# A change to a kernel

A Trainium2 kernel in raw Bass. Each change is traced through the code before it is run; then its result is given, and at the end why.

## The inputs

From the reference program:

~~~python
kernel_name = 'mk_flamingo_gated_d2_seqx_r4_0a4cf0'
~~~

The reference program's inputs, by name, type and shape:

~~~text
x: float32 [2, 1024, 256]
ctx_1024: float32 [2, 77, 256]
mask_BxS2_bf0: bool [2, 77]
g_xattn: float32 [2]
g_ffn: float32 [2]
L0_xattn_Wq: float32 [256, 256]
L0_xattn_bq: float32 [256]
L0_xattn_Wk: float32 [256, 256]
L0_xattn_bk: float32 [256]
L0_xattn_Wv: float32 [256, 256]
L0_xattn_bv: float32 [256]
L0_ffn_w_gate: float32 [768, 256]
L0_ffn_w_up: float32 [768, 256]
L0_ffn_w_down: float32 [256, 768]
L1_xattn_Wq: float32 [256, 256]
L1_xattn_bq: float32 [256]
L1_xattn_Wk: float32 [256, 256]
L1_xattn_bk: float32 [256]
L1_xattn_Wv: float32 [256, 256]
L1_xattn_bv: float32 [256]
L1_xattn_Wo: float32 [256, 256]
L1_xattn_bo: float32 [256]
L1_xattn_logit_scale: float32 [16]
L1_xattn_bias_table: float32 [257, 16]
L1_ffn_w_red: float32 [256, 16]
L1_ffn_wg: float32 [8, 16]
L1_ffn_W1: float32 [8, 256, 512]
L1_ffn_b1: float32 [8, 512]
L1_ffn_W2: float32 [8, 512, 256]
L1_ffn_b2: float32 [8, 256]
~~~

## The kernel

This version passes the check below. Parts that the changes do not touch are left out, as marked.

~~~python
import numpy as np
import concourse.bass as bass
from concourse import mybir
from contextlib import ExitStack
F32 = mybir.dt.float32
BF16 = mybir.dt.bfloat16
I16 = mybir.dt.int16
U16 = mybir.dt.uint16
I32 = mybir.dt.int32
U8 = mybir.dt.uint8
ALU = mybir.AluOpType
ACT = mybir.ActivationFunctionType
AX = mybir.AxisListType
ds = bass.ds
P = 128
NB, S, D = 2, 1024, 256
NT = NB * S // P
TB = S // P
KEYS = 77
CH = D // P
H, HD = 16, 16
HK = H * KEYS
HQ = 4
HQK = HQ * KEYS
NQ = H // HQ
VE = HD + 1
F = 768
FJ = F // P
BLK = 32
QB = 512
NQB = NB * S // QB
E, HID, G = 8, 512, 16
HJ = HID // P
NS = NT + E - 1
MAXD = 128
NEAR = 2
EXT = NEAR * P + KEYS - 1
ROW = D + 4
NMR, RSTD, COEF, IDC = D, D + 1, D + 2, D + 3
EPS = 1e-5
MAGIC = 1.5 * 2.0 ** 23
QMAX = 32767.0
TINY = 1e-12
NEG = -(2.0 ** 126)
NOWHERE = 1 << 20
class Signals:
    def __init__(self, sem):
# ... lines 48 to 60 left out
        self.consts = sem("consts")
# ... lines 62 to 142 left out
        self.mv_c = sem("mv_c")
        self.rstd_c = sem("rstd_c")
# ... lines 145 to 147 left out
        self.near_sb = sem("near_sb")
# ... lines 149 to 161 left out
        self.x3_done = sem("x3_done")
        self.mv_d = sem("mv_d")
        self.rstd_d = sem("rstd_d")
        self.y_d = sem("y_d")
        self.y4T_ps = sem("y4T_ps")
        self.y4T_sb = sem("y4T_sb")
        self.lg_ps = sem("lg_ps")
        self.lg_sb = sem("lg_sb")
        self.lx_sb = sem("lx_sb")
        self.ex_sb = sem("ex_sb")
        self.oh_sb = sem("oh_sb")
        self.cnt_ps = sem("cnt_ps")
        self.pos_sb = sem("pos_sb")
        self.scattered = sem("scattered")
        self.rows_in0 = sem("rows_in0")
        self.rows_in1 = sem("rows_in1")
        self.ys_sb = sem("ys_sb")
        self.ysT_ps = sem("ysT_ps")
        self.ysT_sb = sem("ysT_sb")
        self.h_ps = sem("h_ps")
        self.hb_sb = sem("hb_sb")
        self.gelu_sb = sem("gelu_sb")
        self.hT_ps = sem("hT_ps")
        self.hT_sb = sem("hT_sb")
        self.eo_ps = sem("eo_ps")
        self.res_sb = sem("res_sb")
        self.rows_out0 = sem("rows_out0")
        self.rows_out1 = sem("rows_out1")
        self.dve_step = sem("dve_step")
        self.act_step = sem("act_step")
        self.pool_step = sem("pool_step")
        self.dve_past = sem("dve_past")
        self.pool_past = sem("pool_past")
class Chain:
    def __init__(self, eng, sem):
        self.eng, self.sem, self.base, self.n = eng, sem, 0, 0
    def mark(self, ins):
        self.n += 1
        ins.then_inc(self.sem, 1)
        return self.base + self.n
    def link(self, ins):
        self.eng.wait_ge(self.sem, self.mark(ins))
    def enter(self, i, per):
        self.done, self.per = self.base + self.n, per
        self.base, self.n = self.done + i * per, 0
    def leave(self, times):
        assert self.n == self.per, (self.n, self.per)
        self.base, self.n = self.done + times * self.per, 0
def flamingo_kernel(nc, a, out):
    ctx = ExitStack()
    with ctx:
        def sb(name, shape, dt=F32):
            return ctx.enter_context(nc.sbuf_tensor(name, shape, dt))
        def sem(name):
            return ctx.enter_context(nc.semaphore(name))
        bank = [ctx.enter_context(nc.psum_tensor(f"bank{i}", [P, 512], F32)) for i in range(8)]
        pb = [b[:, :] for b in bank]
        rows_d = nc.dram_tensor("sorted_rows", [NS * P, ROW], F32).ap()
        ext_d = nc.dram_tensor("bias_by_distance", [H, EXT], F32).ap()
        X = sb("x_rows", [P, NT, ROW])
        XI = X[:, :, :].bitcast(I32)
        YT = sb("yT", [P, CH, NB * S])
        BIGG = sb("big_g", [P, FJ * NB * S])
        BIGU = sb("big_u", [P, FJ * NB * S])
        TMP = sb("tmp", [P, 6144])
        FW = sb("ffn_w", [P, 4608])
        GT = BIGG[:, :].rearrange("p (j n) -> p j n", j=FJ)
        UT_ = BIGU[:, :].rearrange("p (j n) -> p j n", j=FJ)
        def part(reg, off, shape, dt=F32):
            n = int(np.prod(shape[1:]))
            words = n if dt in (F32, I32) else n // 2
            v = reg[0:shape[0], off:off + words]
            if dt != F32:
                v = v.bitcast(dt)
            if len(shape) == 3:
                v = v.rearrange("p (a b) -> p a b", a=shape[1])
            if len(shape) == 4:
                v = v.rearrange("p (a b c) -> p a b c", a=shape[1], b=shape[2])
            return v
        ident = sb("ident", [P, P])
# ... lines 242 to 244 left out
        before = sb("before", [P, P], BF16)
        headof = sb("headof", [P, 8])
        expand = part(BIGU, 10880, [H, D])
        mhalf = sb("mhalf", [P, 4])
        half = sb("half", [E, 1])
        ids = sb("ids", [P, NT], I32)
        slot_i = part(BIGG, 4608, [P, NS, E - 1], I32)
        slot = sb("slot", [P, NS, E - 1])
        rank_i = part(BIGG, 4800, [P, E], I32)
# ... lines 254 to 256 left out
        CTX = part(BIGU, 8192, [KEYS, NB, D])
# ... lines 258 to 263 left out
        CTXT = part(BIGU, 8960, [P, CH, NB * KEYS])
# ... lines 265 to 274 left out
        stat = sb("stat", [P, 4, 6])
        mv = sb("mv", [P, 4, 2])
        ve = sb("ve", [P, 4])
        rstd = sb("rstd", [P, 4])
# ... lines 279 to 281 left out
        WN = part(BIGG, 0, [P, 18 * 8, BLK])
        WUT = part(FW, 0, [P, CH, F])
        WGT = part(FW, CH * F, [P, CH, F])
        WDT = part(FW, 2 * CH * F, [P, FJ, D])
# ... lines 286 to 294 left out
        HF = 3 * QB
# ... lines 296 to 316 left out
        KBD = sb("k_blockdiag", [P, NB * CH * 8, KEYS])
# ... lines 318 to 320 left out
        CM = sb("const_rows", [4, NB, HK], BF16)
# ... lines 322 to 326 left out
        BN = part(TMP, 1024, [P, NEAR * 3, HK], BF16)
# ... lines 328 to 335 left out
        WR = part(BIGU, 11136, [P, CH, G])
        WRT = part(BIGU, 11168, [G, D])
# ... lines 338 to 341 left out
        WGNT = sb("wgnT", [G, E])
        GM = sb("gm", [P, CH, E])
        W1 = part(BIGG, 0, [P, E * CH, HID])
        W2 = part(BIGU, 0, [P, E * HJ, D])
        B1 = part(FW, 0, [P, E * HID])
        B2 = part(TMP, 0, [P, E * D])
        y4 = part(BIGG, 8192, [P, 4, D])
        y4T = part(BIGG, 9216, [P, 4, D])
        LG = part(BIGU, 8192, [P, NT, E])
        LX = part(BIGU, 8320, [P, NT, E])
        LM = sb("lm", [P, NT])
        OH = part(BIGU, 8448, [P, NT, E])
        OHB = sb("onehotb", [P, NT, E], BF16)
        TOT = part(BIGU, 8576, [P, NT, E])
        CUM = part(BIGU, 8704, [P, NT + 1, E])
# ... lines 357 to 359 left out
        start128 = sb("start128", [P, E])
        pos_i = sb("pos_i", [P, NT], I32)
        rid = sb("row_ids", [P, 2], I32)
        eslot = sb("eslot", [P, NS])
        ob = part(BIGG, 8704, [P, 2, D])
        EXPS = sb("exp_of_slot", [P, NS], I32)
        YW = YT[:, :, :].rearrange("p a b -> p (a b)")
        rb = part(YW, 0, [P, 2, ROW])
        ys = part(YW, 520, [P, 2, D])
        ysT = part(YW, 1032, [P, 2, D])
        hb = part(YW, 1544, [P, 2, HID])
        hT = part(YW, 2568, [P, 2, HID])
        res = part(BIGG, 8192, [P, 2, D])
        pad = part(BIGG, 4864, [P, ROW])
        s = Signals(sem)
        block = ctx.enter_context(nc.Block())
        @block.sync
        def _(sp):
            def chunks(w):
                return w.rearrange("(c p) n -> p c n", p=P)
            def column(v):
                return v.rearrange("(c p) -> p c", p=P)
            def row(v):
                return v.rearrange("(a n) -> a n", a=1)
# ... lines 384 to 437 left out
            sp.dma_start(W2.rearrange("p (e c) h -> p e c h", e=E),
                         a["L1_ffn_W2"].rearrange("e (c p) h -> p e c h", p=P)).then_inc(s.ld_w2, 16)
            sp.dma_start(B1, row(a["L1_ffn_b1"].rearrange("e h -> (e h)")).to_broadcast([P, E * HID])).then_inc(s.ld_b1, 16)
            sp.wait_ge(s.x3_done, NT)
            sp.dma_start(B2, row(a["L1_ffn_b2"].rearrange("e h -> (e h)")).to_broadcast([P, E * D])).then_inc(s.ld_b2, 16)
            sp.wait_ge(s.scattered, 16 * NT)
            def rows_in(u, t, after):
                if after is not None:
                    sp.wait_ge(s.res_sb, after)
                sp.dma_start(rb[:, u, :], rows_d[ds(t * P, P), :]).then_inc(s.rows_in0 if u == 0 else s.rows_in1, 16)
            rows_in(0, 0, None)
            rows_in(1, 1, None)
            with sp.Fori(1, NS // 2) as i:
                rows_in(0, 2 * i, 2 * i - 1)
                rows_in(1, 2 * i + 1, 2 * i)
            rows_in(0, NS - 1, NS - 2)
        @block.gpsimd
        def _(pool):
            c = Chain(pool, s.pool_step)
# ... lines 457 to 462 left out
            c.link(pool.affine_select(out=flipb[:, :], in_=flipb[:, :], compare_op=ALU.not_equal, fill=1.0,
                                      base=-(P - 1), pattern=[[1, P]], channel_multiplier=1))
            pool.memset(half[:, :], 0.5)
            pool.memset(mhalf[:, :], -0.5).then_inc(s.consts, 1)
            c.link(pool.affine_select(out=headof[:, :], in_=ones[:, 0:8], compare_op=ALU.is_ge, fill=0.0,
                                      base=0, pattern=[[-HD, 8]], channel_multiplier=1))
            c.link(pool.affine_select(out=headof[:, :], in_=headof[:, :], compare_op=ALU.is_ge, fill=0.0,
# ... lines 470 to 485 left out
            def rstds(t, mv_ready, done, per):
                pool.wait_ge(mv_ready, t + 4)
                pool.sem_inc(s.pool_past, 1)
                c.link(pool.tensor_scalar(ve[:, :], mv[:, :, 1], EPS, None, ALU.add))
                pool.tensor_tensor(rstd[:, :], ve[:, :], mhalf[:, :], ALU.pow).then_inc(done, 1)
            with pool.Fori(0, NT // 4) as i:
                c.enter(i, 2)
                rstds(4 * i, s.mv_a, s.rstd_a, 2)
                rstds(4 * i, s.mv_b, s.rstd_b, 2)
            c.leave(NT // 4)
            pool.wait_ge(s.ld_l1, 16 * 14)
            pool.tensor_scalar(keep, keep8[:, :], -1.0, 1.0, ALU.mult, ALU.add).then_inc(s.keep_sb, 1)
            c.link(pool.tensor_scalar(mrow, mrow8[:, :], NEG, None, ALU.mult))
            mrow3 = mrow.rearrange("p (b k) -> p b k", b=NB)
# ... lines 500 to 523 left out
            def all_max(k, ready, done):
                pool.wait_ge(ready, 1)
                pool.partition_all_reduce(sc[:, k + 1:k + 2], sc[:, k:k + 1], P,
                                          bass.bass_isa.ReduceOp.max).then_inc(done, 1)
            all_max(0, s.ax_sb, s.ar_x)
            all_max(2, s.am_g, s.ar_g)
            all_max(4, s.am_z, s.ar_z)
            all_max(6, s.am_u, s.ar_u)
            all_max(8, s.am_p, s.ar_p)
            for n in range(NEAR):
                pool.wait_ge(s.ld_near, 16 * (n + 1))
                for k in range(3):
                    ins = pool.tensor_copy(BN[:, 3 * n + k, :], bstage)
                    if k < 2:
                        c.link(ins)
                        c.link(pool.tensor_tensor(bstage, bstage, BN[:, 3 * n + k, :], ALU.subtract))
                ins.then_inc(s.near_sb, 1)
            with pool.Fori(0, NT // 4) as i:
                c.enter(i, 1)
                rstds(4 * i, s.mv_c, s.rstd_c, 1)
            c.leave(NT // 4)
            with pool.Fori(0, NT // 4) as i:
                c.enter(i, 1)
                rstds(4 * i, s.mv_d, s.rstd_d, 1)
            c.leave(NT // 4)
            pool.wait_ge(s.pads_written, 16)
            pool.wait_ge(s.pos_sb, 1)
            for t in range(NT):
                pool.indirect_dma_start(rows_d, bass.IndirectOffsetOnAxis(pos_i[:, t:t + 1], 0),
                                        X[:, t, :], None).then_inc(s.scattered, 16)
            def rows_out(u, t):
                pool.wait_ge(s.res_sb, t + 1)
                pool.sem_inc(s.pool_past, 1)
                pool.indirect_dma_start(out.rearrange("b s d -> (b s) d"),
                                        bass.IndirectOffsetOnAxis(rid[:, u:u + 1], 0),
                                        res[:, u, :], None, bounds_check=NB * S - 1,
                                        oob_is_err=False).then_inc(s.rows_out0 if u == 0 else s.rows_out1, 16)
            with pool.Fori(0, NS // 2) as i:
                rows_out(0, 2 * i)
# ... lines 563 to 567 left out
        def _(act):
            c = Chain(act, s.act_step)
            def copy(out_, in_, ready, n, done, **k):
                act.wait_ge(ready, n)
                act.activation(out_, in_, ACT.Copy, **k).then_inc(done, 1)
            act.wait_ge(s.ld_l0, 16 * 9)
            act.activation(tg[:, :], gates[:, :], ACT.Tanh).then_inc(s.tg_sb, 1)
            act.wait_ge(s.tg_sb, 1)
            copy(CTXT, pb[0][:, 0:2 * NB * KEYS].rearrange("p (c n) -> p c n", c=CH), s.ctxT_ps, 1, s.ctxT_sb)
# ... lines 577 to 607 left out
            with act.Fori(0, NQB) as q:
                for j in range(FJ):
                    copy(GT[:, j, ds(q * QB, QB)], pb[j], s.gu_ps, FJ * q + j + 1, s.gu_sb)
            act.wait_ge(s.scal_g, 1)
            with act.Fori(0, NQB) as q:
                c.enter(q, 2)
                for h in range(2):
# ... lines 615 to 631 left out
            def ints(q):
                copy(UT_[:, :, ds(q * QB, QB)], GT[:, :, ds(q * QB, QB)], s.tq_p, q + 1, s.no_done, bias=-MAGIC)
# ... lines 634 to 644 left out
            def pair(t):
                for u in range(2):
                    for ci in range(CH):
                        act.wait_ge(s.q_ps, t + u + 1)
                        ins = act.activation(qT[:, u, ci * P:(ci + 1) * P], pb[u][:, ci * P:(ci + 1) * P], ACT.Identity,
                                             bias=bq1[:, ci:ci + 1])
                    ins.then_inc(s.q_sb, 1)
                for k in range(2 * NQ + 2):
                    if k < 2 * NQ:
                        e4 = e_[:, k // NQ, (k % NQ) * HQK:(k % NQ + 1) * HQK]
                        act.wait_ge(s.e_sub, NQ * t + k + 1)
                        act.activation(e4, e4, ACT.Exp).then_inc(s.e_exp, 1)
                    if k >= 2:
                        m = k - 2
                        copy(pT[:, m // NQ, (m % NQ) * 512:(m % NQ + 1) * 512], pb[6 + m % 2][0:KEYS, :],
                             s.pT_ps, NQ * t + m + 1, s.pT_sb)
                        if m == NQ + 1:
                            copy(attT[:, 0, :], pb[0][:, 0:D], s.attT_ps, t + 1, s.attT_sb)
                copy(attT[:, 1, :], pb[1][:, 0:D], s.attT_ps, t + 2, s.attT_sb)
            for b in range(NB):
                pair(b * TB)
                with act.Fori(0, (TB - NEAR) // 2) as i:
                    pair(b * TB + NEAR + 2 * i)
            with act.Fori(0, NT // 4) as i:
                for u in range(4):
                    copy(y4T[:, u, :], pb[u][:, 0:D], s.y4T_ps, 4 * i + u + 1, s.y4T_sb)
            act.wait_ge(s.lx_sb, 1)
            act.activation(LX, LX, ACT.Exp).then_inc(s.ex_sb, 1)
            def expert(u, t, rows):
                act.wait_ge(s.rows_in0 if u == 0 else s.rows_in1, rows)
                act.activation(ys[:, u, :], rb[:, u, 0:D], ACT.Identity, scale=rb[:, u, RSTD:RSTD + 1],
                               bias=rb[:, u, NMR:NMR + 1]).then_inc(s.ys_sb, 1)
            def transposed(u, t):
                copy(ysT[:, u, :], pb[u][:, 0:D], s.ysT_ps, t + 1, s.ysT_sb)
            def gelu(u, t):
                act.wait_ge(s.hb_sb, t + 1)
                act.activation(hb[:, u, :], hb[:, u, :], ACT.Gelu).then_inc(s.gelu_sb, 1)
            with act.Fori(0, NS // 2) as i:
                for u in range(2):
                    expert(u, 2 * i + u, 16 * (i + 1))
                for u in range(2):
                    transposed(u, 2 * i + u)
                for u in range(2):
                    gelu(u, 2 * i + u)
            expert(0, NS - 1, 16 * (NS // 2 + 1))
            transposed(0, NS - 1)
            gelu(0, NS - 1)
        @block.vector
        def _(dve):
            c = Chain(dve, s.dve_step)
            def stats(tiles, ready, after=None):
                if after is not None:
                    dve.wait_ge(*after)
                    dve.sem_inc(s.dve_past, 1)
                marks = [c.mark(dve.bn_stats(stat[:, u, :], x)) for u, x in enumerate(tiles)]
                dve.wait_ge(s.dve_step, marks[3])
                dve.sem_inc(s.dve_past, 1)
                for u in range(4):
                    dve.bn_aggr(mv[:, u, :], stat[:, u, :]).then_inc(ready, 1)
            def normalise(u, y, x):
                return dve.tensor_scalar(y, x, mv[:, u, 0:1], rstd[:, u:u + 1], ALU.subtract, ALU.mult)
            def rows(t):
                return X[:, ds(t, 1), 0:D].rearrange("p a d -> p (a d)")
# ... lines 708 to 745 left out
            def scalar(k, in_, op0, s1, op1=None, s2=None):
                c.link(dve.tensor_scalar(sc[:, k:k + 1], in_, s1, s2, op0, op1 if op1 is not None else ALU.bypass))
# ... lines 748 to 849 left out
            with dve.Fori(0, NT // 4) as i:
# ... lines 851 to 856 left out
                stats([rows(t + u) for u in range(4)], s.mv_c, (s.dve_step, mk))
                dve.wait_ge(s.rstd_c, i + 1)
                for u in range(4):
                    dve.wait_ge(s.y3T_ps, t + u + 1)
                    normalise(u, y3[:, u, :], rows(t + u)).then_inc(s.y_c, 1)
            c.leave(NT // 4)
            def pair(t, i, per):
                c.enter(i, per)
                def head_out(u):
                    dve.wait_ge(s.o_ps, t + u + 1)
                    o = pb[u][:, 0:H * VE].rearrange("p (h d) -> p h d", d=VE)
                    c.link(dve.reciprocal(rd[:, u, :], o[:, :, HD]))
                    dve.tensor_tensor(att[:, u, :].rearrange("p (h d) -> p h d", d=HD), o[:, :, 0:HD],
                                      rd[:, u, :].unsqueeze(2).to_broadcast([P, H, HD]), ALU.mult).then_inc(s.att_sb, 1)
                def residual(u):
                    dve.wait_ge(s.wo_ps, t + u + 1)
                    dve.tensor_tensor(rows(t + u), pb[u][:, 0:D], rows(t + u), ALU.add).then_inc(s.x3_done, 1)
                for k in range(2 * NQ):
                    u, hq = k // NQ, k % NQ
                    if k == NQ + 3:
                        head_out(0)
                    s4 = pb[2 + k % 4][:, 0:HQK].rearrange("p (h k) -> p h k", h=HQ)
                    m4 = mx[:, k % 2, :]
                    dve.wait_ge(s.s_ps, NQ * t + k + 1)
                    c.link(dve.tensor_reduce(m4, s4, AX.X, ALU.max))
                    dve.tensor_tensor(e_[:, u, hq * HQK:(hq + 1) * HQK].rearrange("p (h k) -> p h k", h=HQ), s4,
                                      m4.unsqueeze(2).to_broadcast([P, HQ, KEYS]), ALU.subtract).then_inc(s.e_sub, 1)
                residual(0)
                head_out(1)
                residual(1)
            per = 2 * NQ + 2
            for b in range(NB):
                pair(b * TB, 0, per)
                c.leave(1)
                with dve.Fori(0, (TB - NEAR) // 2) as i:
                    pair(b * TB + NEAR + 2 * i, i, per)
                c.leave((TB - NEAR) // 2)
            with dve.Fori(0, NT // 4) as i:
                c.enter(i, 8)
                t = 4 * i
                stats([rows(t + u) for u in range(4)], s.mv_d, (s.x3_done, t + 4))
                dve.wait_ge(s.rstd_d, i + 1)
                for u in range(4):
                    normalise(u, y4[:, u, :], rows(t + u)).then_inc(s.y_d, 1)
                dve.tensor_copy(X[:, ds(t, 4), RSTD], rstd[:, :])
                dve.scalar_tensor_tensor(X[:, ds(t, 4), NMR], mv[:, :, 0], -1.0, rstd[:, :], ALU.mult, ALU.mult)
                for u in range(4):
                    dve.wait_ge(s.lg_ps, t + u + 1)
                    c.mark(dve.tensor_copy(LG[:, ds(t + u, 1), :].rearrange("p a e -> p (a e)"), pb[4 + u][:, 0:E]))
            c.leave(NT // 4)
            dve.wait_ge(s.dve_step, c.base)
            c.link(dve.tensor_reduce(LM[:, :], LG, AX.X, ALU.max))
            LMB = LM[:, :].unsqueeze(2).to_broadcast([P, NT, E])
            dve.tensor_tensor(LX, LG, LMB, ALU.subtract).then_inc(s.lx_sb, 1)
            c.link(dve.tensor_tensor(OH, LG, LMB, ALU.is_ge))
            c.link(dve.tensor_tensor(OH, OH, rank[:, :].unsqueeze(1).to_broadcast([P, NT, E]), ALU.mult))
# ... lines 913 to 940 left out
            c.link(dve.tensor_reduce(eslot[:, :], slot[:, :, :], AX.X, ALU.add))
            dve.tensor_copy(EXPS[:, :], eslot[:, :]).then_inc(s.slots_sb, 1)
            dve.wait_ge(s.slots_sb, 1)
            dve.wait_ge(s.ld_b1, 16)
            dve.wait_ge(s.ld_b2, 16)
            def bias1(u, t, e):
                dve.wait_ge(s.h_ps, t + 1)
                dve.tensor_tensor(hb[:, u, :], pb[2 + u], B1[:, ds(e * HID, HID)], ALU.add).then_inc(s.hb_sb, 1)
            def hidden(u, t):
                dve.wait_ge(s.hT_ps, t + 1)
                dve.tensor_copy(hT[:, u, :], pb[4 + u]).then_inc(s.hT_sb, 1)
            def result(u, t, e):
                dve.wait_ge(s.eo_ps, t + 1)
                dve.tensor_copy(rid[:, u:u + 1], rb[:, u, IDC:IDC + 1].bitcast(I32))
                c.link(dve.tensor_tensor(ob[:, u, :], pb[6 + u][:, 0:D], B2[:, ds(e * D, D)], ALU.add))
                dve.scalar_tensor_tensor(res[:, u, :], ob[:, u, :], rb[:, u, COEF:COEF + 1], rb[:, u, 0:D],
                                         ALU.mult, ALU.add).then_inc(s.res_sb, 1)
            def experts(us, t, waits):
                es = [dve.value_load(EXPS[0:1, ds(t + u, 1)], min_val=0, max_val=E - 1) for u in us]
                for u in us:
                    bias1(u, t + u, es[u])
                for u in us:
                    hidden(u, t + u)
                for u in us:
                    if waits is not None:
                        dve.wait_ge(s.rows_out0 if u == 0 else s.rows_out1, waits)
                    result(u, t + u, es[u])
            c.enter(0, 2)
            experts((0, 1), 0, None)
            c.leave(1)
            with dve.Fori(1, NS // 2) as i:
                c.enter(i - 1, 2)
                experts((0, 1), 2 * i, 16 * i)
            c.leave(NS // 2 - 1)
            c.enter(0, 1)
            experts((0,), NS - 1, 16 * (NS // 2))
            c.leave(1)
        @block.tensor
        def _(pe):
            def mm(out_, lhsT, rhs, first, last):
                return pe.matmul(out_, lhsT=lhsT, rhs=rhs, start=first, stop=last)
            pe.wait_ge(s.consts, 1)
            pe.wait_ge(s.ld_l0, 16 * 9)
            for ci in range(CH):
# ... lines 985 to 1019 left out
            def transposed(ps, y, done):
                for ci in range(CH):
                    ins = pe.transpose(ps[:, ci * P:(ci + 1) * P], y[:, ci * P:(ci + 1) * P], ident[:, :])
                ins.then_inc(done, 1)
# ... lines 1024 to 1067 left out
            WF = BIGG[:, 0:4608]
# ... lines 1069 to 1096 left out
            def y3_in(q):
                for u in range(4):
                    pe.wait_ge(s.y_c, 4 * q + u + 1)
                    if q:
                        pe.wait_ge(s.y3T_sb, 4 * q + u - 3)
                    transposed(pb[4 + u], y3[:, u, :], s.y3T_ps)
# ... lines 1103 to 1106 left out
                if q:
                    y3_in(q - 1)
            y3_in(NQB - 1)
            def pair(b, t, near):
                for u in range(2):
                    pe.wait_ge(s.y3T_sb, NT)
                    for dj in range(CH):
                        for ci in range(CH):
                            ins = mm(pb[u][:, dj * P:(dj + 1) * P], WQ1[:, ci, dj * P:(dj + 1) * P],
                                     YT[:, ci, ds((t + u) * P, P)], ci == 0, ci == CH - 1)
                    ins.then_inc(s.q_ps, 1)
                def scores(k):
                    u, hq = k // NQ, k % NQ
                    ps = pb[2 + k % 4][:, 0:HQK]
                    cols = slice(hq * HQK, (hq + 1) * HQK)
                    ci, n = hq // 2, (b * CH + hq // 2) * 8 + (hq % 2) * HQ
                    mm(ps, qT[:, u, ci * P:(ci + 1) * P], KBD[:, n:n + HQ, :].rearrange("p h k -> p (h k)"), True, False)
                    if near:
                        for m in range(3):
                            mm(ps, flipb[:, :], BN[:, 3 * u + m, cols], False, False)
                    ins = mm(ps, onesb[0:1 if near else 4, :], CM[0:1 if near else 4, b, cols], False, True)
                    ins.then_inc(s.s_ps, 1)
# ... lines 1129 to 1142 left out
                def project_in(u):
                    pe.wait_ge(s.att_sb, t + u + 1)
                    transposed(pb[u], att[:, u, :], s.attT_ps)
# ... lines 1146 to 1164 left out
                project(1)
                pe.wait_ge(s.x3_done, t + 2)
            pe.wait_ge(s.kbd_sb, 1)
            pe.wait_ge(s.wo_sb, 1)
            pe.wait_ge(s.ld_const, 16 * 7)
            pe.wait_ge(s.near_sb, NEAR)
            for b in range(NB):
                pair(b, b * TB, True)
                with pe.Fori(0, (TB - NEAR) // 2) as i:
                    pair(b, b * TB + NEAR + 2 * i, False)
            with pe.Fori(0, NT // 4) as i:
                for u in range(4):
                    pe.wait_ge(s.y_d, 4 * i + u + 1)
                    transposed(pb[u], y4[:, u, :], s.y4T_ps)
                for u in range(4):
                    pe.wait_ge(s.y4T_sb, 4 * i + u + 1)
                    for ci in range(CH):
                        ins = mm(pb[4 + u][:, 0:E], y4T[:, u, ci * P:(ci + 1) * P], GM[:, ci, :], ci == 0, ci == CH - 1)
                    ins.then_inc(s.lg_ps, 1)
            pe.wait_ge(s.oh_sb, 1)
            oh = OHB[:, :, :].rearrange("p t e -> p (t e)")
            mm(pb[0][:, 0:NT * E], before[:, :], oh, True, True)
            mm(pb[1][:, 0:NT * E], onesb[:, :], oh, True, True).then_inc(s.cnt_ps, 1)
            pe.wait_ge(s.pos_sb, 1)
            pe.wait_ge(s.slots_sb, 1)
            pe.wait_ge(s.ld_w1, 16)
            pe.wait_ge(s.ld_w2, 16)
            def experts(us, t):
                es = [pe.value_load(EXPS[0:1, ds(t + u, 1)], min_val=0, max_val=E - 1) for u in us]
                W1f = W1.rearrange("p n h -> p (n h)")
                W2f = W2.rearrange("p n h -> p (n h)")
                for u in us:
                    pe.wait_ge(s.ys_sb, t + u + 1)
                    transposed(pb[u], ys[:, u, :], s.ysT_ps)
                for u in us:
                    pe.wait_ge(s.ysT_sb, t + u + 1)
                    for ci in range(CH):
                        ins = mm(pb[2 + u], ysT[:, u, ci * P:(ci + 1) * P], W1f[:, ds(es[u] * (CH * HID) + ci * HID, HID)],
                                 ci == 0, ci == CH - 1)
                    ins.then_inc(s.h_ps, 1)
                for u in us:
                    pe.wait_ge(s.gelu_sb, t + u + 1)
                    for j in range(HJ):
                        ins = pe.transpose(pb[4 + u][:, j * P:(j + 1) * P], hb[:, u, j * P:(j + 1) * P], ident[:, :])
                    ins.then_inc(s.hT_ps, 1)
                for u in us:
                    pe.wait_ge(s.hT_sb, t + u + 1)
                    for j in range(HJ):
                        ins = mm(pb[6 + u][:, 0:D], hT[:, u, j * P:(j + 1) * P], W2f[:, ds(es[u] * (HJ * D) + j * D, D)],
                                 j == 0, j == HJ - 1)
                    ins.then_inc(s.eo_ps, 1)
                pe.wait_ge(s.res_sb, t + len(us))
            with pe.Fori(0, NS // 2) as i:
                experts((0, 1), 2 * i)
            experts((0,), NS - 1)
_INS = ["x", "ctx_1024", "mask_BxS2_bf0", "g_xattn", "g_ffn",
        "L0_xattn_Wq", "L0_xattn_bq", "L0_xattn_Wk", "L0_xattn_bk", "L0_xattn_Wv", "L0_xattn_bv",
        "L0_ffn_w_gate", "L0_ffn_w_up", "L0_ffn_w_down",
# ... lines 1223 to 1225 left out
def kernel(**inputs):
# ... lines 1227 to 1230 left out
    for name in _INS:
        v = np.ascontiguousarray(inputs[name])
        arrays[f"in_{name}"] = v
        args[name] = nc.dram_tensor(f"in_{name}", v.shape, mybir.dt.from_np(v.dtype), kind="ExternalInput").ap()
    out = nc.dram_tensor("out_0", (NB, S, D), F32, kind="ExternalOutput").ap()
# ... lines 1236 to 1239 left out
~~~

## The check

Each version is built for the chip and then run in the instruction-level simulator with its race detector on. The run must end, and the outputs must be finite and agree with the reference within bounds. A version can fail by a data race, a semaphore race, a deadlock, NaN or inf, wrong values, a read of memory that it has not written, or a refusal by the build. The simulator fills memory that was never written with NaN and refuses most reads of bytes that still belong to an earlier tile. The race detector takes semaphore waits and drains, with what follows from them, as order. Queue order serves between TensorE's matmuls and transposes, except in the row-tile case below; on another engine it does not order a compute instruction's write after an earlier compute instruction's read, whatever the distance. It also counts as data races, when nothing orders them, two engines on one PSUM bank and 32-partition quadrant, reads included; two matmuls from different row tiles of one tiling mode into one bank and quadrant; and two Pool instructions in which different Q7 cores both read or both write the same 16 partitions, the cores being counted from each operand's start partition. A wait on an engine's compute instruction covers its earlier compute instructions. Most reads of SBUF or PSUM bytes last written under another tensor's name are refused, padding included.

## Change 1, to the kernel above

~~~diff
--- before.py
+++ after.py
@@ -32,6 +32,7 @@
 E, HID, G = 8, 512, 16
 HJ = HID // P
 NS = NT + E - 1
+NP = NS // 2
 MAXD = 128
 NEAR = 2
 EXT = NEAR * P + KEYS - 1
@@ -166,15 +167,13 @@
         self.y4T_ps = sem("y4T_ps")
         self.y4T_sb = sem("y4T_sb")
         self.lg_ps = sem("lg_ps")
-        self.lg_sb = sem("lg_sb")
         self.lx_sb = sem("lx_sb")
         self.ex_sb = sem("ex_sb")
         self.oh_sb = sem("oh_sb")
         self.cnt_ps = sem("cnt_ps")
         self.pos_sb = sem("pos_sb")
         self.scattered = sem("scattered")
-        self.rows_in0 = sem("rows_in0")
-        self.rows_in1 = sem("rows_in1")
+        self.rows_in = sem("rows_in")
         self.ys_sb = sem("ys_sb")
         self.ysT_ps = sem("ysT_ps")
         self.ysT_sb = sem("ysT_sb")
@@ -245,8 +244,9 @@
         before = sb("before", [P, P], BF16)
         headof = sb("headof", [P, 8])
         expand = part(BIGU, 10880, [H, D])
-        mhalf = sb("mhalf", [P, 4])
+        mhalf = sb("mhalf", [P, NT])
         half = sb("half", [E, 1])
+        warm = sb("warm", [1, 1])
         ids = sb("ids", [P, NT], I32)
         slot_i = part(BIGG, 4608, [P, NS, E - 1], I32)
         slot = sb("slot", [P, NS, E - 1])
@@ -360,16 +360,19 @@
         start128 = sb("start128", [P, E])
         pos_i = sb("pos_i", [P, NT], I32)
         rid = sb("row_ids", [P, 2], I32)
+        mv4 = sb("mv4", [P, NT, 2])
+        ve4 = sb("ve4", [P, NT])
+        rstd4 = sb("rstd4", [P, NT])
         eslot = sb("eslot", [P, NS])
-        ob = part(BIGG, 8704, [P, 2, D])
         EXPS = sb("exp_of_slot", [P, NS], I32)
         YW = YT[:, :, :].rearrange("p a b -> p (a b)")
-        rb = part(YW, 0, [P, 2, ROW])
-        ys = part(YW, 520, [P, 2, D])
-        ysT = part(YW, 1032, [P, 2, D])
-        hb = part(YW, 1544, [P, 2, HID])
-        hT = part(YW, 2568, [P, 2, HID])
-        res = part(BIGG, 8192, [P, 2, D])
+        rb = [part(BIGG, 8192, [P, NP + 1, ROW]), part(BIGU, 8192, [P, NP, ROW])]
+        ys = part(YW, 0, [P, 2, D])
+        ysT = part(YW, 512, [P, 2, D])
+        hb = part(YW, 1024, [P, 2, HID])
+        hT = part(YW, 2048, [P, 2, HID])
+        res = part(YW, 3072, [P, 2, D])
+        ob = part(YW, 3584, [P, 2, D])
         pad = part(BIGG, 4864, [P, ROW])
         s = Signals(sem)
         block = ctx.enter_context(nc.Block())
@@ -441,16 +444,11 @@
             sp.wait_ge(s.x3_done, NT)
             sp.dma_start(B2, row(a["L1_ffn_b2"].rearrange("e h -> (e h)")).to_broadcast([P, E * D])).then_inc(s.ld_b2, 16)
             sp.wait_ge(s.scattered, 16 * NT)
-            def rows_in(u, t, after):
-                if after is not None:
-                    sp.wait_ge(s.res_sb, after)
-                sp.dma_start(rb[:, u, :], rows_d[ds(t * P, P), :]).then_inc(s.rows_in0 if u == 0 else s.rows_in1, 16)
-            rows_in(0, 0, None)
-            rows_in(1, 1, None)
-            with sp.Fori(1, NS // 2) as i:
-                rows_in(0, 2 * i, 2 * i - 1)
-                rows_in(1, 2 * i + 1, 2 * i)
-            rows_in(0, NS - 1, NS - 2)
+            rows_t = rows_d.rearrange("(t p) c -> p t c", p=P)
+            for u in range(2):
+                sp.dma_start(rb[u][:, 0, :], rows_t[:, u, :]).then_inc(s.rows_in, 16)
+            for u in range(2):
+                sp.dma_start(rb[u][:, 1:, :], rows_t[:, 2 + u::2, :]).then_inc(s.rows_in, 16)
         @block.gpsimd
         def _(pool):
             c = Chain(pool, s.pool_step)
@@ -463,6 +461,7 @@
             c.link(pool.affine_select(out=flipb[:, :], in_=flipb[:, :], compare_op=ALU.not_equal, fill=1.0,
                                       base=-(P - 1), pattern=[[1, P]], channel_multiplier=1))
             pool.memset(half[:, :], 0.5)
+            pool.memset(warm[:, :], 0.0)
             pool.memset(mhalf[:, :], -0.5).then_inc(s.consts, 1)
             c.link(pool.affine_select(out=headof[:, :], in_=ones[:, 0:8], compare_op=ALU.is_ge, fill=0.0,
                                       base=0, pattern=[[-HD, 8]], channel_multiplier=1))
@@ -487,7 +486,7 @@
                 pool.wait_ge(mv_ready, t + 4)
                 pool.sem_inc(s.pool_past, 1)
                 c.link(pool.tensor_scalar(ve[:, :], mv[:, :, 1], EPS, None, ALU.add))
-                pool.tensor_tensor(rstd[:, :], ve[:, :], mhalf[:, :], ALU.pow).then_inc(done, 1)
+                pool.tensor_tensor(rstd[:, :], ve[:, :], mhalf[:, 0:4], ALU.pow).then_inc(done, 1)
             with pool.Fori(0, NT // 4) as i:
                 c.enter(i, 2)
                 rstds(4 * i, s.mv_a, s.rstd_a, 2)
@@ -530,6 +529,10 @@
             all_max(4, s.am_z, s.ar_z)
             all_max(6, s.am_u, s.ar_u)
             all_max(8, s.am_p, s.ar_p)
+            with pool.Fori(0, NT // 4) as i:
+                c.enter(i, 1)
+                rstds(4 * i, s.mv_c, s.rstd_c, 1)
+            c.leave(NT // 4)
             for n in range(NEAR):
                 pool.wait_ge(s.ld_near, 16 * (n + 1))
                 for k in range(3):
@@ -538,21 +541,16 @@
                         c.link(ins)
                         c.link(pool.tensor_tensor(bstage, bstage, BN[:, 3 * n + k, :], ALU.subtract))
                 ins.then_inc(s.near_sb, 1)
-            with pool.Fori(0, NT // 4) as i:
-                c.enter(i, 1)
-                rstds(4 * i, s.mv_c, s.rstd_c, 1)
-            c.leave(NT // 4)
-            with pool.Fori(0, NT // 4) as i:
-                c.enter(i, 1)
-                rstds(4 * i, s.mv_d, s.rstd_d, 1)
-            c.leave(NT // 4)
+            pool.wait_ge(s.mv_d, NT)
+            c.link(pool.tensor_scalar(ve4[:, :], mv4[:, :, 1], EPS, None, ALU.add))
+            pool.tensor_tensor(rstd4[:, :], ve4[:, :], mhalf[:, :], ALU.pow).then_inc(s.rstd_d, 1)
             pool.wait_ge(s.pads_written, 16)
             pool.wait_ge(s.pos_sb, 1)
             for t in range(NT):
                 pool.indirect_dma_start(rows_d, bass.IndirectOffsetOnAxis(pos_i[:, t:t + 1], 0),
                                         X[:, t, :], None).then_inc(s.scattered, 16)
             def rows_out(u, t):
-                pool.wait_ge(s.res_sb, t + 1)
+                pool.wait_ge(s.res_sb, 2 + t + 1)
                 pool.sem_inc(s.pool_past, 1)
                 pool.indirect_dma_start(out.rearrange("b s d -> (b s) d"),
                                         bass.IndirectOffsetOnAxis(rid[:, u:u + 1], 0),
@@ -570,6 +568,7 @@
             def copy(out_, in_, ready, n, done, **k):
                 act.wait_ge(ready, n)
                 act.activation(out_, in_, ACT.Copy, **k).then_inc(done, 1)
+            act.wait_ge(s.consts, 1)
             act.wait_ge(s.ld_l0, 16 * 9)
             act.activation(tg[:, :], gates[:, :], ACT.Tanh).then_inc(s.tg_sb, 1)
             act.wait_ge(s.tg_sb, 1)
@@ -608,6 +607,7 @@
             with act.Fori(0, NQB) as q:
                 for j in range(FJ):
                     copy(GT[:, j, ds(q * QB, QB)], pb[j], s.gu_ps, FJ * q + j + 1, s.gu_sb)
+            act.activation(warm[:, :], warm[:, :], ACT.Sigmoid)
             act.wait_ge(s.scal_g, 1)
             with act.Fori(0, NQB) as q:
                 c.enter(q, 2)
@@ -662,33 +662,45 @@
                             copy(attT[:, 0, :], pb[0][:, 0:D], s.attT_ps, t + 1, s.attT_sb)
                 copy(attT[:, 1, :], pb[1][:, 0:D], s.attT_ps, t + 2, s.attT_sb)
             for b in range(NB):
-                pair(b * TB)
                 with act.Fori(0, (TB - NEAR) // 2) as i:
-                    pair(b * TB + NEAR + 2 * i)
+                    pair(b * TB + 2 * i)
+                pair(b * TB + TB - NEAR)
             with act.Fori(0, NT // 4) as i:
                 for u in range(4):
-                    copy(y4T[:, u, :], pb[u][:, 0:D], s.y4T_ps, 4 * i + u + 1, s.y4T_sb)
+                    copy(y4T[:, u, :], pb[u][:, 0:D], s.y4T_ps, 4 + 4 * i + u + 1, s.y4T_sb)
             act.wait_ge(s.lx_sb, 1)
             act.activation(LX, LX, ACT.Exp).then_inc(s.ex_sb, 1)
-            def expert(u, t, rows):
-                act.wait_ge(s.rows_in0 if u == 0 else s.rows_in1, rows)
-                act.activation(ys[:, u, :], rb[:, u, 0:D], ACT.Identity, scale=rb[:, u, RSTD:RSTD + 1],
-                               bias=rb[:, u, NMR:NMR + 1]).then_inc(s.ys_sb, 1)
-            def transposed(u, t):
-                copy(ysT[:, u, :], pb[u][:, 0:D], s.ysT_ps, t + 1, s.ysT_sb)
-            def gelu(u, t):
-                act.wait_ge(s.hb_sb, t + 1)
+            def normalised(u, i):
+                row = rb[u][:, ds(i, 1), :].rearrange("p a c -> p (a c)")
+                act.activation(ys[:, u, :], row[:, 0:D], ACT.Identity, scale=row[:, RSTD:RSTD + 1],
+                               bias=row[:, NMR:NMR + 1]).then_inc(s.ys_sb, 1)
+            def transposed(u, i):
+                copy(ysT[:, u, :], pb[u][:, 0:D], s.ysT_ps, 2 * i + u + 1, s.ysT_sb)
+            def gelu(u, i):
+                act.wait_ge(s.hb_sb, 2 * i + u + 1)
                 act.activation(hb[:, u, :], hb[:, u, :], ACT.Gelu).then_inc(s.gelu_sb, 1)
-            with act.Fori(0, NS // 2) as i:
-                for u in range(2):
-                    expert(u, 2 * i + u, 16 * (i + 1))
-                for u in range(2):
-                    transposed(u, 2 * i + u)
-                for u in range(2):
-                    gelu(u, 2 * i + u)
-            expert(0, NS - 1, 16 * (NS // 2 + 1))
-            transposed(0, NS - 1)
-            gelu(0, NS - 1)
+            act.activation(warm[:, :], warm[:, :], ACT.Gelu)
+            act.wait_ge(s.rows_in, 16 * 2)
+            for u in range(2):
+                normalised(u, 0)
+            for u in range(2):
+                transposed(u, 0)
+            act.wait_ge(s.rows_in, 16 * 4)
+            for u in range(2):
+                normalised(u, 1)
+            def step(i, now, nxt, nxt2):
+                gelu(0, i)
+                for u in nxt:
+                    transposed(u, i + 1)
+                if len(now) > 1:
+                    gelu(1, i)
+                for u in nxt2:
+                    normalised(u, i + 2)
+            with act.Fori(0, NP - 2) as i:
+                step(i, (0, 1), (0, 1), (0, 1))
+            step(NP - 2, (0, 1), (0, 1), (0,))
+            step(NP - 1, (0, 1), (0,), ())
+            step(NP, (0,), (), ())
         @block.vector
         def _(dve):
             c = Chain(dve, s.dve_step)
@@ -860,7 +872,7 @@
                     dve.wait_ge(s.y3T_ps, t + u + 1)
                     normalise(u, y3[:, u, :], rows(t + u)).then_inc(s.y_c, 1)
             c.leave(NT // 4)
-            def pair(t, i, per):
+            def pair(t, tile, i, per):
                 c.enter(i, per)
                 def head_out(u):
                     dve.wait_ge(s.o_ps, t + u + 1)
@@ -870,7 +882,7 @@
                                       rd[:, u, :].unsqueeze(2).to_broadcast([P, H, HD]), ALU.mult).then_inc(s.att_sb, 1)
                 def residual(u):
                     dve.wait_ge(s.wo_ps, t + u + 1)
-                    dve.tensor_tensor(rows(t + u), pb[u][:, 0:D], rows(t + u), ALU.add).then_inc(s.x3_done, 1)
+                    dve.tensor_tensor(rows(tile + u), pb[u][:, 0:D], rows(tile + u), ALU.add).then_inc(s.x3_done, 1)
                 for k in range(2 * NQ):
                     u, hq = k // NQ, k % NQ
                     if k == NQ + 3:
@@ -884,26 +896,36 @@
                 residual(0)
                 head_out(1)
                 residual(1)
-            per = 2 * NQ + 2
+                dve.wait_ge(s.x3_done, t + 2)
+                dve.sem_inc(s.dve_past, 1)
+                for u in range(2):
+                    mk = c.mark(dve.bn_stats(stat[:, u, :], rows(tile + u)))
+                dve.wait_ge(s.dve_step, mk)
+                dve.sem_inc(s.dve_past, 1)
+                for u in range(2):
+                    dve.bn_aggr(mv4[:, ds(tile + u, 1), :].rearrange("p a k -> p (a k)"), stat[:, u, :]).then_inc(s.mv_d, 1)
+            per = 2 * NQ + 4
             for b in range(NB):
-                pair(b * TB, 0, per)
+                with dve.Fori(0, (TB - NEAR) // 2) as i:
+                    pair(b * TB + 2 * i, b * TB + NEAR + 2 * i, i, per)
+                c.leave((TB - NEAR) // 2)
+                pair(b * TB + TB - NEAR, b * TB, 0, per)
                 c.leave(1)
-                with dve.Fori(0, (TB - NEAR) // 2) as i:
-                    pair(b * TB + NEAR + 2 * i, i, per)
-                c.leave((TB - NEAR) // 2)
+            dve.sem_inc(s.y4T_ps, 4)
+            dve.wait_ge(s.rstd_d, 1)
             with dve.Fori(0, NT // 4) as i:
-                c.enter(i, 8)
-                t = 4 * i
-                stats([rows(t + u) for u in range(4)], s.mv_d, (s.x3_done, t + 4))
-                dve.wait_ge(s.rstd_d, i + 1)
-                for u in range(4):
-                    normalise(u, y4[:, u, :], rows(t + u)).then_inc(s.y_d, 1)
-                dve.tensor_copy(X[:, ds(t, 4), RSTD], rstd[:, :])
-                dve.scalar_tensor_tensor(X[:, ds(t, 4), NMR], mv[:, :, 0], -1.0, rstd[:, :], ALU.mult, ALU.mult)
-                for u in range(4):
-                    dve.wait_ge(s.lg_ps, t + u + 1)
-                    c.mark(dve.tensor_copy(LG[:, ds(t + u, 1), :].rearrange("p a e -> p (a e)"), pb[4 + u][:, 0:E]))
+                c.enter(i, 1)
+                for u in range(4):
+                    t = 4 * i + u
+                    dve.wait_ge(s.y4T_ps, t + 1)
+                    dve.tensor_scalar(y4[:, u, :], rows(t), mv4[:, ds(t, 1), 0], rstd4[:, ds(t, 1)],
+                                      ALU.subtract, ALU.mult).then_inc(s.y_d, 1)
+                dve.wait_ge(s.lg_ps, i + 1)
+                c.mark(dve.tensor_copy(LG[:, ds(4 * i, 4), :],
+                                       pb[4][:, 0:4 * E].rearrange("p (t e) -> p t e", e=E)))
             c.leave(NT // 4)
+            dve.tensor_copy(X[:, :, RSTD], rstd4[:, :])
+            dve.scalar_tensor_tensor(X[:, :, NMR], mv4[:, :, 0], -1.0, rstd4[:, :], ALU.mult, ALU.mult)
             dve.wait_ge(s.dve_step, c.base)
             c.link(dve.tensor_reduce(LM[:, :], LG, AX.X, ALU.max))
             LMB = LM[:, :].unsqueeze(2).to_broadcast([P, NT, E])
@@ -943,37 +965,43 @@
             dve.wait_ge(s.slots_sb, 1)
             dve.wait_ge(s.ld_b1, 16)
             dve.wait_ge(s.ld_b2, 16)
-            def bias1(u, t, e):
-                dve.wait_ge(s.h_ps, t + 1)
+            def bias1(u, i):
+                e = dve.value_load(EXPS[0:1, ds(2 * i + u, 1)], min_val=0, max_val=E - 1)
+                dve.wait_ge(s.h_ps, 2 * i + u + 1)
                 dve.tensor_tensor(hb[:, u, :], pb[2 + u], B1[:, ds(e * HID, HID)], ALU.add).then_inc(s.hb_sb, 1)
-            def hidden(u, t):
-                dve.wait_ge(s.hT_ps, t + 1)
+            def hidden(u, i):
+                dve.wait_ge(s.hT_ps, 2 * i + u + 1)
                 dve.tensor_copy(hT[:, u, :], pb[4 + u]).then_inc(s.hT_sb, 1)
-            def result(u, t, e):
-                dve.wait_ge(s.eo_ps, t + 1)
-                dve.tensor_copy(rid[:, u:u + 1], rb[:, u, IDC:IDC + 1].bitcast(I32))
+            def result(u, i, first=False):
+                row = rb[u][:, ds(i, 1), :].rearrange("p a c -> p (a c)")
+                e = dve.value_load(EXPS[0:1, ds(2 * i + u, 1)], min_val=0, max_val=E - 1)
+                if not first:
+                    dve.wait_ge(s.rows_out0 if u == 0 else s.rows_out1, 16 * i)
+                dve.tensor_copy(rid[:, u:u + 1], row[:, IDC:IDC + 1].bitcast(I32))
+                dve.wait_ge(s.eo_ps, 2 * i + u + 1)
                 c.link(dve.tensor_tensor(ob[:, u, :], pb[6 + u][:, 0:D], B2[:, ds(e * D, D)], ALU.add))
-                dve.scalar_tensor_tensor(res[:, u, :], ob[:, u, :], rb[:, u, COEF:COEF + 1], rb[:, u, 0:D],
+                dve.scalar_tensor_tensor(res[:, u, :], ob[:, u, :], row[:, COEF:COEF + 1], row[:, 0:D],
                                          ALU.mult, ALU.add).then_inc(s.res_sb, 1)
-            def experts(us, t, waits):
-                es = [dve.value_load(EXPS[0:1, ds(t + u, 1)], min_val=0, max_val=E - 1) for u in us]
-                for u in us:
-                    bias1(u, t + u, es[u])
-                for u in us:
-                    hidden(u, t + u)
-                for u in us:
-                    if waits is not None:
-                        dve.wait_ge(s.rows_out0 if u == 0 else s.rows_out1, waits)
-                    result(u, t + u, es[u])
+            def step(i, now, prev, first=False):
+                for u in now:
+                    bias1(u, i)
+                for u in prev:
+                    result(u, i - 1, first)
+                for u in now:
+                    hidden(u, i)
+            dve.sem_inc(s.res_sb, 2)
+            dve.wait_ge(s.rows_in, 16 * 4)
+            step(0, (0, 1), ())
             c.enter(0, 2)
-            experts((0, 1), 0, None)
+            step(1, (0, 1), (0, 1), True)
             c.leave(1)
-            with dve.Fori(1, NS // 2) as i:
-                c.enter(i - 1, 2)
-                experts((0, 1), 2 * i, 16 * i)
-            c.leave(NS // 2 - 1)
-            c.enter(0, 1)
-            experts((0,), NS - 1, 16 * (NS // 2))
+            with dve.Fori(2, NP) as i:
+                c.enter(i - 2, 2)
+                step(i, (0, 1), (0, 1))
+            c.leave(NP - 2)
+            c.enter(0, 3)
+            step(NP, (0,), (0, 1))
+            step(NP + 1, (), (0,))
             c.leave(1)
         @block.tensor
         def _(pe):
@@ -1107,13 +1135,13 @@
                 if q:
                     y3_in(q - 1)
             y3_in(NQB - 1)
-            def pair(b, t, near):
+            def pair(b, t, tile, near):
                 for u in range(2):
                     pe.wait_ge(s.y3T_sb, NT)
                     for dj in range(CH):
                         for ci in range(CH):
                             ins = mm(pb[u][:, dj * P:(dj + 1) * P], WQ1[:, ci, dj * P:(dj + 1) * P],
-                                     YT[:, ci, ds((t + u) * P, P)], ci == 0, ci == CH - 1)
+                                     YT[:, ci, ds((tile + u) * P, P)], ci == 0, ci == CH - 1)
                     ins.then_inc(s.q_ps, 1)
                 def scores(k):
                     u, hq = k // NQ, k % NQ
@@ -1167,11 +1195,11 @@
             pe.wait_ge(s.kbd_sb, 1)
             pe.wait_ge(s.wo_sb, 1)
             pe.wait_ge(s.ld_const, 16 * 7)
-            pe.wait_ge(s.near_sb, NEAR)
             for b in range(NB):
-                pair(b, b * TB, True)
                 with pe.Fori(0, (TB - NEAR) // 2) as i:
-                    pair(b, b * TB + NEAR + 2 * i, False)
+                    pair(b, b * TB + 2 * i, b * TB + NEAR + 2 * i, False)
+                pe.wait_ge(s.near_sb, NEAR)
+                pair(b, b * TB + TB - NEAR, b * TB, True)
             with pe.Fori(0, NT // 4) as i:
                 for u in range(4):
                     pe.wait_ge(s.y_d, 4 * i + u + 1)
@@ -1179,8 +1207,9 @@
                 for u in range(4):
                     pe.wait_ge(s.y4T_sb, 4 * i + u + 1)
                     for ci in range(CH):
-                        ins = mm(pb[4 + u][:, 0:E], y4T[:, u, ci * P:(ci + 1) * P], GM[:, ci, :], ci == 0, ci == CH - 1)
-                    ins.then_inc(s.lg_ps, 1)
+                        ins = mm(pb[4][:, u * E:(u + 1) * E], y4T[:, u, ci * P:(ci + 1) * P], GM[:, ci, :],
+                                 ci == 0, ci == CH - 1)
+                ins.then_inc(s.lg_ps, 1)
             pe.wait_ge(s.oh_sb, 1)
             oh = OHB[:, :, :].rearrange("p t e -> p (t e)")
             mm(pb[0][:, 0:NT * E], before[:, :], oh, True, True)
@@ -1189,34 +1218,48 @@
             pe.wait_ge(s.slots_sb, 1)
             pe.wait_ge(s.ld_w1, 16)
             pe.wait_ge(s.ld_w2, 16)
-            def experts(us, t):
-                es = [pe.value_load(EXPS[0:1, ds(t + u, 1)], min_val=0, max_val=E - 1) for u in us]
-                W1f = W1.rearrange("p n h -> p (n h)")
-                W2f = W2.rearrange("p n h -> p (n h)")
-                for u in us:
-                    pe.wait_ge(s.ys_sb, t + u + 1)
-                    transposed(pb[u], ys[:, u, :], s.ysT_ps)
-                for u in us:
-                    pe.wait_ge(s.ysT_sb, t + u + 1)
-                    for ci in range(CH):
-                        ins = mm(pb[2 + u], ysT[:, u, ci * P:(ci + 1) * P], W1f[:, ds(es[u] * (CH * HID) + ci * HID, HID)],
-                                 ci == 0, ci == CH - 1)
-                    ins.then_inc(s.h_ps, 1)
-                for u in us:
-                    pe.wait_ge(s.gelu_sb, t + u + 1)
-                    for j in range(HJ):
-                        ins = pe.transpose(pb[4 + u][:, j * P:(j + 1) * P], hb[:, u, j * P:(j + 1) * P], ident[:, :])
-                    ins.then_inc(s.hT_ps, 1)
-                for u in us:
-                    pe.wait_ge(s.hT_sb, t + u + 1)
-                    for j in range(HJ):
-                        ins = mm(pb[6 + u][:, 0:D], hT[:, u, j * P:(j + 1) * P], W2f[:, ds(es[u] * (HJ * D) + j * D, D)],
-                                 j == 0, j == HJ - 1)
-                    ins.then_inc(s.eo_ps, 1)
-                pe.wait_ge(s.res_sb, t + len(us))
-            with pe.Fori(0, NS // 2) as i:
-                experts((0, 1), 2 * i)
-            experts((0,), NS - 1)
+            W1f = W1.rearrange("p n h -> p (n h)")
+            W2f = W2.rearrange("p n h -> p (n h)")
+            def inputs(u, i):
+                pe.wait_ge(s.ys_sb, 2 * i + u + 1)
+                transposed(pb[u], ys[:, u, :], s.ysT_ps)
+            def layer1(u, i):
+                e = pe.value_load(EXPS[0:1, ds(2 * i + u, 1)], min_val=0, max_val=E - 1)
+                pe.wait_ge(s.ysT_sb, 2 * i + u + 1)
+                for ci in range(CH):
+                    ins = mm(pb[2 + u], ysT[:, u, ci * P:(ci + 1) * P], W1f[:, ds(e * (CH * HID) + ci * HID, HID)],
+                             ci == 0, ci == CH - 1)
+                ins.then_inc(s.h_ps, 1)
+            def hiddenT(u, i):
+                pe.wait_ge(s.gelu_sb, 2 * i + u + 1)
+                for j in range(HJ):
+                    ins = pe.transpose(pb[4 + u][:, j * P:(j + 1) * P], hb[:, u, j * P:(j + 1) * P], ident[:, :])
+                ins.then_inc(s.hT_ps, 1)
+            def layer2(u, i):
+                e = pe.value_load(EXPS[0:1, ds(2 * i + u, 1)], min_val=0, max_val=E - 1)
+                pe.wait_ge(s.res_sb, 2 * i + u + 1)
+                pe.wait_ge(s.hT_sb, 2 * i + u + 1)
+                for j in range(HJ):
+                    ins = mm(pb[6 + u][:, 0:D], hT[:, u, j * P:(j + 1) * P], W2f[:, ds(e * (HJ * D) + j * D, D)],
+                             j == 0, j == HJ - 1)
+                ins.then_inc(s.eo_ps, 1)
+            def step(i, now, nxt, prev):
+                for u in now:
+                    layer1(u, i)
+                for u in nxt:
+                    inputs(u, i + 1)
+                for u in prev:
+                    layer2(u, i - 1)
+                for u in now:
+                    hiddenT(u, i)
+            for u in range(2):
+                inputs(u, 0)
+            step(0, (0, 1), (0, 1), ())
+            with pe.Fori(1, NP - 1) as i:
+                step(i, (0, 1), (0, 1), (0, 1))
+            step(NP - 1, (0, 1), (0,), (0, 1))
+            step(NP, (0,), (), (0, 1))
+            step(NP + 1, (), (), (0,))
 _INS = ["x", "ctx_1024", "mask_BxS2_bf0", "g_xattn", "g_ffn",
         "L0_xattn_Wq", "L0_xattn_bq", "L0_xattn_Wk", "L0_xattn_bk", "L0_xattn_Wv", "L0_xattn_bv",
         "L0_ffn_w_gate", "L0_ffn_w_up", "L0_ffn_w_down",
~~~

### Trace

1. Hunks, in order.
 - `NP = NS // 2`: NS = 16+7 = 23, so NP = 11.
 - `rows_in0` and `rows_in1` become one `rows_in`; unused `lg_sb` goes.
 - `mhalf` widens to [128,16]; new `warm`, `mv4`, `ve4`, `rstd4`.
 - `rb` becomes two large buffers in BIGG and BIGU at 8192; `ys`, `ysT`, `hb`, `hT`, `res`, `ob` are re-placed in YW.
 - SP: four row DMAs, all on `rows_in`.
 - Pool: `mv_c` loop moved before the near loop; one `rstd_d` computation over 16 columns; `rows_out` offset by 2.
 - ACT: waits for `consts`, warm activations, pair order, `y4T_ps` offset 4, pipelined expert steps.
 - DVE: `tile` index, statistics inside `pair`, y4 loop, pipelined experts.
 - PE: pair order, logits in one bank, pipelined experts.

2. Shapes of the new buffers. `rb[0]` holds 12*260 = 3120 words from 8192 to 11312, inside BIGG's 6*2048 = 12288. `rb[1]` holds 11*260 = 2860 words, ending at 11052. W1 ends at 16*512 = 8192 and W2 at 32*256 = 8192, so neither is touched. `rows_t[:, 2::2]` gives t = 2..22, 11 tiles, equal to `rb[0][:, 1:]`; `3::2` gives 3..21, 10 tiles, equal to `rb[1][:, 1:]`. YW's last buffer ends at 3584+512 = 4096 = 2*2048. Everything fits.

3. Does the DMA into `rb[0]` overwrite y4 or y4T while in use? SP waits `scattered` for 16*NT; Pool scatters after `pos_sb`, which follows the logits and counts. The y4 reads are therefore over. Some DVE lines between `pos_sb` and `slots_sb` are left out, so their reads of BIGU cannot be judged.

4. Pair order. Per batch the loop runs t = 0..5 with tile = 2..7, then t = 6,7 with tile = 0,1. ACT and the semaphores use t; DVE's rows and PE's YT slice use tile. The chain count is 8 reduces + 2 reciprocals + 2 `bn_stats` marks = 12 = `2 * NQ + 4`. The wait `x3_done` at t+2 orders the residuals before `bn_stats`; `mk` orders `bn_stats` before `bn_aggr`. The next iteration's reduce link lies after `bn_aggr`, so its wait covers the old read of `stat`. `mv_d` reaches 16, what Pool waits for. Parts of PE's `pair` and the addresses of `bstage`, `e_` and `pT` are left out; overlap of the near loop with far pairs cannot be settled from the print.

5. B2 loads into TMP 0..2048 over BN at 1024. It waits `x3_done` 16, and the last residual follows PE's last `wo_ps`; that covers the last BN read.

6. Two engines increment `y4T_ps`: can the DVE's 4 and the PE's be confused? The `sem_inc` of 4 precedes every `y_d`, and PE's transposes wait `y_d`. For tiles 0..3 DVE needs 1..4, met by its own 4; for t = 4 it needs 5, PE's first transpose, which read y4[0]. ACT needs 4+1 for its first copy. The order is fixed, so the offset is sound.

7. Logits bank. Four groups write `pb[4]` columns 0:8, 8:16, 16:24, 24:32. Each starts after the previous finished, so a cleared written-bit harms no open sum; by the Trainium skill's PSUM page only bits, not data, are cleared. DVE reads after `lg_ps` i+1. PE's next logits follow `y_d` of the next trip, issued by DVE after the copy, which that wait covers. ACT's rewrite of y4T waits a later transpose, covering PE's earlier matmuls.

8. `warm`: the memset precedes the `mhalf` memset that raises `consts`, which ACT awaits. The later Gelu on `warm` follows many cross-engine waits that pass through later ACT work, such as `e_sub` and `lx_sb`. No unwritten read. `rstd4` is linked after `ve4`, and `rstd_d` is awaited by DVE before use.

9. Expert pipeline, step i = 1: PE runs layer1(1), inputs(2), layer2(0), hiddenT(1). `hb` rewrite by bias1(1) waits `h_ps` 3, after PE's hiddenT(0). `ysT` rewrite waits `ysT_ps` of i+1, after layer1(i). `pb[6+u]` in layer2(i) waits `res_sb` 2i+u+1; with the initial 2, at i = 1, u = 0 that is 3, result(0,0). Hence bank 6 is free. Pool awaits 2+t+1 and DVE awaits `rows_out` 16*i, one store in flight per slot. Last trip: PE layer2(0,11) needs `res_sb` 23, reached after result(0,10): 2+21 = 23. Chain counts are 2, 2 and 3. No cycle appears.

10. The first rows. SP issues with no wait between:
 `sp.dma_start(rb[u][:, 0, :], rows_t[:, u, :]).then_inc(s.rows_in, 16)` twice, then
 `sp.dma_start(rb[u][:, 1:, :], ...).then_inc(s.rows_in, 16)` twice.
 All four can be in flight. ACT does `act.wait_ge(s.rows_in, 16 * 2)` and reads `rb[0][:, 0]` and `rb[1][:, 0]`. Can something other than the first two DMAs bring the count to 32? Each DMA posts 16 separate increments from its engines; the Trainium skill's DMA page says that two DMAs in flight on one semaphore let a later one's early completions fill an earlier one's count, and that completion is not FIFO per issuing engine. Example: DMA 1 has posted 15, DMA 2 has 15, DMA 3 has 2: 32 is met with data of `rb[0][:, 0]` missing. Nothing on SP holds DMA 3 until ACT has passed its wait.

11. Does another line close it? ACT's preceding wait is `lx_sb`, which says nothing of the rows; DVE's `rows_in` 64 wait is a full count but on another engine, and ACT does not wait on it before `normalised(u, 0)`. The old code had a semaphore per slot, each later load held by `res_sb`. The wait at 64 is itself sound, being the total. So 32 is an ambiguous threshold, and the first reads of `rb` hang on it.

12. Weighing. The new expert pipeline and the offset semaphores trace clean. The partial wait at 32 of 64 on one semaphore with four unordered DMAs is a fault on every schedule as far as order goes: different increments can meet it. The unordered read of `rb` is a consequence of that same wait. The forecast is a report of a semaphore race on `rows_in`; the residual doubt is whether the check treats DMAs of one queue as finishing in order, and what the left-out lines hold.

Verdict before the run: it fails with a semaphore race (chance of passing: 13 in 100).

### Result

The version failed with a semaphore race.

~~~text
SemaphoreRace: Activation (I-1059) waits for semaphore $227 rows_in >= 32, which can be met by SP (I-105) (incremented it to 16), SP (I-106) (incremented it to 32) and also by SP (I-107) (incremented it to 48), SP (I-108) (incremented it to 64): on hardware the wait may pass after either.
~~~

## Trying a fix

Step 10 found it: Activation's wait for `rows_in` >= 32 (I-1059) should count SP's I-105 and I-106, yet I-107 and I-108 may contribute. Both later DMAs must be ordered behind those two completions; one wait on SP supplies that. The full-count waits at 64 need nothing.

~~~diff
--- before.py
+++ after.py
@@ -448,4 +448,5 @@
             for u in range(2):
                 sp.dma_start(rb[u][:, 0, :], rows_t[:, u, :]).then_inc(s.rows_in, 16)
+            sp.wait_ge(s.rows_in, 16 * 2)
             for u in range(2):
                 sp.dma_start(rb[u][:, 1:, :], rows_t[:, 2 + u::2, :]).then_inc(s.rows_in, 16)
~~~

SP can reach 32 only through both first-row DMAs, so every increment of the bulk loads comes after the increments that Activation counts. That is order enough even if Activation waits later. No cycle arises, since SP waits only for its own issued loads, and totals stay 64. The remaining risk is a data race hidden by this message, chiefly around buffers placed or used in left-out lines; the printed expert pipeline recounts clean. Chance of passing: 84 in 100.

The patched version passed the check.

The pass confirms that one wait on SP ends the ambiguity; the patched version was not run on a chip. It cures the fault, with more order than the data need: the bulk loads fill other tiles of `rb`, yet lose their overlap with the first two. "Both later DMAs must be ordered behind those two completions" is false: a second semaphore for the bulk loads, with the waits at 64 changed to match, would also serve.

## Why change 1 failed

The deciding rule, from the Trainium skill's DMA page, is that a count short of the full total, fed by several DMAs in flight, does not say which of them landed. The kernel before the change had `rows_in0` and `rows_in1`, and each later load was held by `s.res_sb`.

The hazard exists on a chip too: the DMA page reports stale data on trn2 when one DMA's early completions fill another's count. The stale read itself was not run here.

The trace in hindsight. The trace's forecast was right. Steps 10 and 11 decided it, and both hold. The failing run settles step 12's doubt whether the check treats DMAs of one queue as finishing in order: it does not. Steps 3 and 4 left doubts on lines not printed. In the patched version the check found no fault there.

To carry over. When loads that had their own semaphores are merged onto one, look at every wait that asks for less than the total. Each increment that it does not count must be ordered after the wait, or after the increments that it counts. Where neither holds, the count does not say which DMA landed.
